# A change to a kernel

A Trainium2 kernel in raw Bass. Each change is traced through the code before it is run; then its result is given, and at the end why.

## The inputs

From the reference program:

~~~python
kernel_name = 'mk_adj_preln_d2_adj_128_7fbbe4'
~~~

The reference program's inputs, by name, type and shape:

~~~text
x: float32 [16, 1024, 128]
adj: float32 [16, 1024, 1024]
nodemask: int32 [16, 1024]
L0_gnn_W0: float32 [128, 128]
L0_gnn_b0: float32 [128]
L0_gnn_W1: float32 [128, 128]
L0_gnn_b1: float32 [128]
L0_gnn_W2: float32 [128, 128]
L0_gnn_b2: float32 [128]
L1_gnn_Wr1: float32 [128, 128]
L1_gnn_Wx1: float32 [128, 128]
L1_gnn_b1: float32 [128]
L1_gnn_g1: float32 [128]
L1_gnn_be1: float32 [128]
L1_gnn_Wr2: float32 [128, 128]
L1_gnn_Wx2: float32 [128, 128]
L1_gnn_b2: float32 [128]
L1_gnn_g2: float32 [128]
L1_gnn_be2: float32 [128]
L1_gnn_Wr3: float32 [128, 128]
L1_gnn_Wx3: float32 [128, 128]
L1_gnn_b3: float32 [128]
L1_gnn_g3: float32 [128]
L1_gnn_be3: float32 [128]
L1_gnn_Wl: float32 [384, 128]
L1_gnn_bl: float32 [128]
~~~

## The kernel

This version passes the check below. Parts that the changes do not touch are left out, as marked.

~~~python
from contextlib import ExitStack
import numpy as np
import concourse.bass as bass
from concourse import mybir
F32 = mybir.dt.float32
F32R = mybir.dt.float32r
F16 = mybir.dt.float16
BF16 = mybir.dt.bfloat16
FP8 = mybir.dt.float8e4
U8 = mybir.dt.uint8
I32 = mybir.dt.int32
ALU = mybir.AluOpType
ACT = mybir.ActivationFunctionType
AXX = mybir.AxisListType.X
G = 16
N = 1024
D = 128
NK = 8
# ... lines 19 to 28 left out
def bc(ap, n):
    return ap.unsqueeze(2).to_broadcast([ap.shape[0], ap.shape[1], n])
def blk(k):
    return slice(k * 128, k * 128 + 128)
def half(j):
    return slice(j * 512, j * 512 + 512)
def flat2(t):
    return t[:].rearrange("p k d -> p (k d)")
def over_rows(row):
    return row.unsqueeze(1).to_broadcast([128, NK, 128])
class Scope:
    def __init__(self, nc, ctx, name, bank=None):
        self.nc, self.ctx, self.name, self.bank, self.taken = nc, ctx, name, bank, 0
    def sb(self, name, shape, dt=F32):
        return self.ctx.enter_context(self.nc.sbuf_tensor(f"{self.name}_{name}", shape, dt))
    def ps(self, name, shape, dt=F32):
        return self.ctx.enter_context(self.nc.psum_tensor(f"{self.name}_{name}", shape, dt))
    def sems(self, names):
        names = names.split()
        if self.bank is None:
            return {n: self.ctx.enter_context(self.nc.semaphore(f"{self.name}_{n}")) for n in names}
        first, self.taken = self.taken, self.taken + len(names)
        assert self.taken <= len(self.bank)
        return dict(zip(names, self.bank[first:]))
# ... lines 53 to 67 left out
def build(nc, A):
    with ExitStack() as top:
        def sb(name, shape, dt=F32):
            return top.enter_context(nc.sbuf_tensor(name, shape, dt))
        C = {}
        C["ident"] = sb("ident", [128, 128])
# ... lines 74 to 80 left out
        C["mf"] = sb("mf", [128, 128])
# ... lines 82 to 84 left out
        S = {}
        for n in ("x1", "z1", "z2", "ag1", "ag2"):
# ... lines 87 to 97 left out
        C["W"] = sb("W", [128, 12, 128])
        C["rows"] = sb("rows", [128, 10, 128])
        C["cols"] = sb("cols", [128, 6])
        C["rdeg"] = sb("rdeg", [128, G, NK])
        C["rho"] = sb("rho", [128, G, NK])
        C["mf2"] = sb("mf2", [128, G * NK])
# ... lines 104 to 109 left out
        C["part"] = [C["adj"][2 + g // NK][:, g % NK, :] for g in range(G)]
        layer1_third(nc, A, C, S)
        final(nc, A, C, S)
def setup(nc, A, C):
    with ExitStack() as ctx:
        P = Scope(nc, ctx, "s", C["bank"][1])
        S = P.sems("mask ident low upper mine fills")
# ... lines 117 to 121 left out
        def pool(e):
            e.memset(C["ident"][:], 0.0).then_inc(S["fills"], 1)
            e.memset(t[:, 0, :], 0.0).then_inc(S["fills"], 1)
            e.wait_ge(S["fills"], 1)
            e.affine_select(out=C["ident"][:], in_=C["ident"][:], compare_op=ALU.not_equal, fill=1.0, base=0,
                            pattern=[[-1, 128]], channel_multiplier=1).then_inc(S["ident"], 1)
# ... lines 128 to 130 left out
            e.wait_ge(S["ident"], 1)
            e.wait_ge(S["low"], 1)
            e.tensor_tensor(t[:, 1, :], t[:, 0, :], C["ident"][:], ALU.add).then_inc(S["upper"], 1)
        def dve(e):
# ... lines 135 to 141 left out
            e.tensor_copy(C["mf"][:], mi[:]).then_inc(S["mine"], 1)
            e.wait_ge(S["mine"], 2)
            e.tensor_scalar(C["mv"][:], C["mf"][:], 0.0, None, ALU.not_equal)
            e.memset(C["two1"][:, 1:2], 1.0)
            e.memset(C["zero1"][:, 1:2], 1.0)
            e.wait_ge(S["ident"], 1)
            e.tensor_copy(C["ident8"][:], C["ident"][:], saturate=False)
# ... lines 149 to 154 left out
def weights(nc, A, C):
    with ExitStack() as ctx:
        P = Scope(nc, ctx, "w")
        S = P.sems("loads")
        def sp(e):
            e.dma_start(C["W"][:], A["W"]).then_inc(S["loads"], 16)
            e.dma_start(C["rows"][:], A["rows"].partition_broadcast(128)).then_inc(S["loads"], 16)
            e.dma_start(C["cols"][:], A["cols"]).then_inc(S["loads"], 16)
            e.wait_ge(S["loads"], 48)
        def dve(e):
            e.memset(C["onesf"][:], 1.0)
            e.tensor_tensor(C["mf2"][:], C["mf"][:], C["mf"][:], ALU.mult)
        run(nc, dve=dve, sp=sp)
def col8(t, g):
    return t[:, g * NK:g * NK + NK]
class DilationPlan:
    def __init__(self, out):
        self.out, self.pend, self.signs = out, [], []
        self.fills, self.filled, self.rows = [(k, i, h) for k in range(NK) for i in range(Q) for h in range(2)], 0, 0
# ... lines 174 to 200 left out
    def rowload(self):
        self.out.append(("row", self.rows))
        self.signs.append(("sign", self.rows))
        self.rows += 1
# ... lines 205 to 302 left out
def layer0(nc, A, C, S):
    with ExitStack() as ctx:
        P = Scope(nc, ctx, "a", C["bank"][0])
        E = P.sems("w xl xld xs tln relu ph hr sq cl nrm rn vn tnh nh nl cos ew agg ev tpost xadd "
                   "bst bag lnsd lnrs lnr " + " ".join(f"adj{i}{k}" for i in range(2) for k in range(NK)))
        T = P.sems("ats0 ats1 at af0 af1 af2 sign low au x ct ru vr sd v8 wd av b1 rw tr kp kps0 kps1")
        W, rows = P.sb("W", [128, 3, 128]), P.sb("rows", [128, 3, 128])
# ... lines 310 to 317 left out
        acc = [P.ps(f"acc{i}", [128, 512]) for i in range(2)]
        cos = [P.ps(f"cos{i}", [128, 512]) for i in range(2)]
        pp = P.ps("pp", [128, NK, 128])
        lnst, lnmv = P.sb("lnst", [128, NK, 6]), P.sb("lnmv", [128, NK, 2])
        lnsd, lnrs = P.sb("lnsd", [128, NK]), P.sb("lnrs", [128, NK])
        ss, s2, s3, rn = (P.sb(n, [128, NK]) for n in ("rnss", "rns2", "rns3", "rnrn"))
# ... lines 324 to 339 left out
        Dp = P.ps("D", [128, 2, 512])
# ... lines 341 to 351 left out
        def sp(e):
            clear(e, C["bank"][1])
            e.dma_start(W[:], A["W"][:, 0:3, :]).then_inc(E["w"], 16)
            e.dma_start(rows[:], A["rows"][0:3, :].partition_broadcast(128)).then_inc(E["w"], 16)
            for kind, *a in plan:
                if kind == "adjload":
# ... lines 358 to 360 left out
                    e.dma_start(adj[g % 2][:, k, :], A["adjT"][g, blk(k), :]).then_inc(E[f"adj{g % 2}{k}"], 16)
                elif kind == "lnload":
# ... lines 363 to 365 left out
                    e.dma_start(flat2(tmp), A["x"][g]).then_inc(E["xl"], 16)
                elif kind == "xfirst":
                    e.dma_start(flat2(xt), A["x"][a[0]]).then_inc(E["xld"], 16)
                elif kind == "xload":
# ... lines 370 to 374 left out
                    e.dma_start(flat2(xt), A["x"][g]).then_inc(E["xld"], 16)
                elif kind == "postb":
                    g = UNITS[a[0]][0]
                    e.wait_ge(E["xadd"], g + 1)
                    e.dma_start(S["x1"][g], flat2(xt)).then_inc(E["xs"], 16)
                elif kind == "fill":
# ... lines 381 to 384 left out
                    e.dma_start(ats[h][:], A["adjT"][quad * Q + i][half(h), blk(k)].rearrange(
                        "(q p) n -> p q n", p=128)).then_inc(T[f"ats{h}"], 16)
                elif kind == "row":
# ... lines 388 to 391 left out
                    e.dma_start(af[r % 3][:], A["adj"][n // NK * Q + i, blk(n % NK), half(j)]).then_inc(
# ... lines 393 to 400 left out
        def pool(e):
            for kind, *a in plan:
                if kind == "fill":
# ... lines 404 to 408 left out
                    e.tensor_scalar(AT[i][:, 4 * h:4 * h + 4, blk(k)].bitcast(U8), ats[h][:], 0.0, ONE8,
                                    ALU.is_gt, ALU.mult).then_inc(T["at"], 1)
        def pe(e):
            def transposes(src, done):
                for k in range(NK):
                    t = e.transpose(pp[:, k, :], src(k), C["ident"][:])
# ... lines 415 to 417 left out
            for kind, *a in plan:
# ... lines 419 to 426 left out
                elif kind == "ha":
# ... lines 428 to 436 left out
                    for k in range(NK):
                        t = e.matmul(pp[:, k, :], hT[g % 2][:, blk(k)], W[:, i, :], start=True, stop=True)
# ... lines 439 to 443 left out
                elif kind == "posta":
# ... lines 445 to 447 left out
                    transposes(lambda k: hT[UNITS[u][0] % 2][:, blk(k)], E["tpost"])
                elif kind == "cos":
# ... lines 450 to 456 left out
                    e.matmul(cos[j][:], n[:, blk(k)], n[:, half(j)], start=True, stop=False)
                    e.matmul(cos[j][:], n[:, blk(k)], m[:, half(j)], start=False, stop=False)
                    e.matmul(cos[j][:], m[:, blk(k)], n[:, half(j)], start=False, stop=True).then_inc(E["cos"], 1)
# ... lines 460 to 467 left out
                elif kind == "first":
# ... lines 469 to 477 left out
                    for q in others:
                        e.matmul(rank(i)[:, 132:134], AT[i][:, q, blk(k)], (C["two1"] if q < k else C["zero1"])[:],
                                 start=(q == others[0]), stop=(q == others[-1]))
                    count(i, AT[i][:, k, blk(k)])
# ... lines 482 to 489 left out
                elif kind == "wide":
# ... lines 491 to 501 left out
                    for q in range(4 * j, 4 * j + 4):
                        t = e.matmul(Dp[:, j, q * 128 - j * 512:512],
                                     Sd[i][K % 2][:] if q == k else AT[i][:, q, blk(k)],
                                     C["UL"][:, 0:512 - (q * 128 - j * 512)], start=(q == 4 * j),
                                     stop=(q == 4 * j + 3), skip_group_check=True)
                    t.then_inc(T["wd"], 1)
                elif kind == "mask":
                    m, = a
                    quad, i, q = m // 32, m % 32 // NK, m % NK
                    for j in range(2):
# ... lines 512 to 516 left out
                        for b in range(4):
                            t = e.matmul(Dp[:, j, blk(b)], R[i][:, 4 * j + b, blk(q)], C["ident8"][:],
                                         start=True, stop=True)
                        t.then_inc(T["tr"], 1)
        def act(e):
            for kind, *a in plan:
# ... lines 523 to 526 left out
                elif kind == "lnc":
# ... lines 528 to 531 left out
                    e.activation(hT[g % 2][:], flat2(pp), ACT.Relu).then_inc(E["relu"], 1)
                elif kind == "hb":
# ... lines 534 to 536 left out
                    for k in range(NK):
                        t = e.activation(tmp[:, k, :], H[:, k, :], ACT.Square, accum_out=ss[:, k:k + 1])
                    t.then_inc(E["sq"], 1)
                elif kind == "hc":
                    u, = a
                    e.wait_ge(E["cl"], u + 1)
                    e.activation(s3[:], s2[:], ACT.Sqrt).then_inc(E["nrm"], 1)
                elif kind == "hf":
# ... lines 545 to 548 left out
                    e.activation(nh[u % 2][:], flat2(pp), ACT.Copy).then_inc(E["nh"], 1)
                elif kind == "evac":
                    u, j = a
                    e.wait_ge(E["agg"], 16 * u + 15 + j)
                    e.activation(hT[u % 2][:, half(j)], acc[j][:],
                                 ACT.Relu if UNITS[u][1] < 2 else ACT.Copy).then_inc(E["ev"], 1)
# ... lines 555 to 562 left out
                elif kind == "rule":
                    n, r = a
                    e.wait_ge(T["ru"], ticks(n, r) + (10 if r == 0 else 9))
                    for i in range(Q):
                        e.activation(vr[:, i, :], rank(i)[:, 0:128], ACT.Abs, bias=sm["b2"][:, i:i + 1],
                                     scale=sm["sc"][:, i:i + 1]).then_inc(T["vr"], 1)
                elif kind == "wide":
# ... lines 570 to 576 left out
                    e.activation(v[c % 3][:], Dp[:, j, :], ACT.Abs,
                                 bias=b1[:, i:i + 1] if j else sm["b"][:, i:i + 1],
                                 scale=sm["sc"][:, i:i + 1]).then_inc(T["av"], 1)
                    if j == 0:
                        if n:
                            e.wait_ge(T["av"], 8 * (n - 1) + 2 * i + 2)
                        e.activation(b1[:, i:i + 1], Dp[:, 0, 511:512], ACT.Identity, bias=sm["b"][:, i:i + 1],
                                     scale=sm["sc"][:, i:i + 1]).then_inc(T["b1"], 1)
        def dve(e):
# ... lines 586 to 588 left out
            for kind, *a in plan:
# ... lines 590 to 613 left out
                elif kind == "hb":
# ... lines 615 to 620 left out
                    e.tensor_tensor(Hr[u % 2][:], pp[:], over_rows(rows[:, UNITS[u][1], :]), ALU.add).then_inc(E["hr"], 1)
                elif kind == "hc":
                    u, = a
                    e.wait_ge(E["sq"], u + 1)
                    e.tensor_scalar(s2[:], ss[:], 1e-24, None, ALU.max).then_inc(E["cl"], 1)
                elif kind == "hd":
                    u, = a
                    e.wait_ge(E["nrm"], u + 1)
                    e.reciprocal(rn[:], s3[:]).then_inc(E["rn"], 1)
                    e.wait_ge(E["rn"], u + 1)
                    e.tensor_tensor(tmp[:], Hr[u % 2][:], bc(rn[:], 128), ALU.mult).then_inc(E["vn"], 1)
                elif kind == "ho":
                    u, = a
                    e.wait_ge(E["nh"], u + 1)
                    e.tensor_tensor(nl[u % 2][:], flat2(pp), nh[u % 2][:].bitcast(F32), ALU.subtract).then_inc(E["nl"], 1)
# ... lines 636 to 648 left out
                elif kind == "start":
# ... lines 650 to 655 left out
                    if k:
                        e.tensor_tensor(AT[i][:, 0:k, blk(k)], AT[i][:, 0:k, blk(k)], R[i][:, 0:k, blk(k)],
# ... lines 658 to 661 left out
                    e.scalar_tensor_tensor(Au[:], ab[:, blk(k)], 0.0, C["tri"][:], ALU.max, ALU.mult,
                                           saturate=False).then_inc(T["au"], 1)
                    e.wait_ge(T["au"], Q * n + i + 1)
                    e.scalar_tensor_tensor(X[i][:], AT[i][:, k, blk(k)], 2.0, Au[:], ALU.mult, ALU.subtract,
# ... lines 666 to 703 left out
                elif kind == "check":
                    n, = a
                    rr = round_of(n, ROUNDS[n % NK] - 1)
                    for i in range(Q):
# ... lines 708 to 712 left out
                        e.scalar_tensor_tensor(v8[:], Sd[i][0][:], 1.0, Sd[i][1][:], ALU.mult, ALU.not_equal,
                                               accum_out=C["flags"][:, c:c + 1], saturate=False).then_inc(T["v8"], 1)
# ... lines 715 to 723 left out
                elif kind == "mask":
# ... lines 725 to 728 left out
                    for j in range(2):
                        e.wait_ge(T["tr"], 2 * m + j + 1)
# ... lines 731 to 733 left out
def changed(nc, C):
    with ExitStack() as ctx:
        P = Scope(nc, ctx, "n")
        S = P.sems("sums total")
        r, ones, ps = P.sb("r", [128, 1]), P.sb("ones", [128, 128]), P.ps("ps", [128, 1])
        def pe(e):
            e.wait_ge(S["sums"], 1)
            e.matmul(ps[:], ones[:], r[:], start=True, stop=True).then_inc(S["total"], 1)
        def dve(e):
            e.memset(ones[:], 1.0)
            e.tensor_reduce(r[:], C["flags"][:], AXX, ALU.add).then_inc(S["sums"], 1)
            e.wait_ge(S["total"], 1)
            e.tensor_copy(C["flag"][:], ps[:])
        run(nc, pe=pe, dve=dve)
    return nc.values_load(C["flag"][0:1, 0:1], min_val=0, max_val=128 * 128 * 128)
def dilate_all(nc, A, C, S):
    with ExitStack() as ctx:
        P = Scope(nc, ctx, "g", C["bank"][1])
        E = P.sems("load at sign low x rank rule vr sd wd av b1 row tr kp")
        mi, mf, mv = P.sb("mi", [128, NK], I32), P.sb("mf", [128, NK]), P.sb("mv", [128, NK])
# ... lines 754 to 760 left out
        Dp = P.ps("D", [128, 2, 512])
# ... lines 762 to 785 left out
        def ranks(e):
            e.activation(vr[:], Dp[:, 0, 0:128], ACT.Abs, bias=sm["b2"][:, 0:1],
                         scale=sm["sc"][:, 0:1]).then_inc(E["vr"], 1)
# ... lines 789 to 791 left out
        with nc.Fori(0, G) as g:
            def graph(t):
                return t[bass.ds(g, 1)]
            def prepare(k):
                def sp(e):
                    if k == 0:
                        e.dma_start(mi[:], A["mask"][:, bass.ds(g * NK, NK)]).then_inc(E["load"], 16)
                    e.dma_start(ats[:], graph(A["adjT"]).rearrange("o n m -> (o n) m")[:, blk(k)].rearrange(
                        "(q p) n -> p q n", p=128)).then_inc(E["load"], 16)
                    e.dma_start(af[:], graph(A["adj"]).rearrange("o n m -> (o n) m")[blk(k), :]).then_inc(E["load"], 16)
                    e.wait_ge(E["load"], 48 if k == 0 else 32)
                def pool(e):
                    e.wait_ge(E["load"], 48 if k == 0 else 32)
                    e.tensor_scalar(AT[:, :, blk(k)].bitcast(U8), ats[:], 0.0, ONE8, ALU.is_gt,
# ... lines 806 to 809 left out
                def dve(e):
                    if k == 0:
                        e.wait_ge(E["load"], 48)
                        e.tensor_copy(mf[:], mi[:]).then_inc(E["low"], 1)
                        e.wait_ge(E["low"], 1)
                        e.tensor_scalar(mv[:], mf[:], 0.0, None, ALU.not_equal)
                stage(act=act, dve=dve, pool=pool, sp=sp)
            def start(k):
                others = [q for q in range(NK) if q != k]
                def pe(e):
                    e.wait_ge(E["low"], 1)
                    for q in others:
                        e.matmul(Dp[:, 0, 132:134], AT[:, q, blk(k)], (C["two1"] if q < k else C["zero1"])[:],
                                 start=(q == others[0]), stop=(q == others[-1]))
                    e.matmul(Dp[:, 0, 0:129], AT[:, k, blk(k)], C["U2"][:, 0:129], start=True,
# ... lines 825 to 829 left out
                def dve(e):
                    if k:
                        e.tensor_tensor(AT[:, 0:k, blk(k)], AT[:, 0:k, blk(k)], R[:, 0:k, blk(k)], ALU.is_gt,
                                        saturate=False)
                    e.scalar_tensor_tensor(Au[:], Ab[:, blk(k)], 0.0, C["tri"][:], ALU.max, ALU.mult,
                                           saturate=False).then_inc(E["low"], 1)
                    e.wait_ge(E["low"], 1)
                    e.scalar_tensor_tensor(X[:], AT[:, k, blk(k)], 2.0, Au[:], ALU.mult, ALU.subtract,
# ... lines 838 to 855 left out
            def wide(k):
                def pe(e):
                    for j in range(2):
                        for q in range(4 * j, 4 * j + 4):
                            t = e.matmul(Dp[:, j, q * 128 - j * 512:512], Sd[:] if q == k else AT[:, q, blk(k)],
                                         C["UL"][:, 0:512 - (q * 128 - j * 512)], start=(q == 4 * j),
                                         stop=(q == 4 * j + 3), skip_group_check=True)
                        t.then_inc(E["wd"], 1)
                def act(e):
                    e.wait_ge(E["wd"], 1)
                    e.activation(b1[:], Dp[:, 0, 511:512], ACT.Identity, bias=sm["b"][:, 0:1],
                                 scale=sm["sc"][:, 0:1]).then_inc(E["b1"], 1)
                    e.activation(v[:, half(0)], Dp[:, 0, :], ACT.Abs, bias=sm["b"][:, 0:1],
                                 scale=sm["sc"][:, 0:1]).then_inc(E["av"], 1)
                    e.wait_ge(E["wd"], 2)
                    e.wait_ge(E["b1"], 1)
                    e.activation(v[:, half(1)], Dp[:, 1, :], ACT.Abs, bias=b1[:, 0:1],
                                 scale=sm["sc"][:, 0:1]).then_inc(E["av"], 1)
                def dve(e):
                    for j in range(2):
                        e.wait_ge(E["av"], j + 1)
                        e.scalar_tensor_tensor(R[:, k, half(j)], v[:, half(j)], sm["sf"][:, 0:1], Ab[:, half(j)],
                                               ALU.not_equal, ALU.is_lt, saturate=False).then_inc(E["row"], 1)
                stage(pe=pe, act=act, dve=dve)
            def mask(q):
                def pe(e):
                    for j in range(2):
                        for b in range(4):
                            t = e.matmul(Dp[:, j, blk(b)], R[:, 4 * j + b, blk(q)], C["ident8"][:], start=True, stop=True)
                        t.then_inc(E["tr"], 1)
                def dve(e):
                    for j in range(2):
                        e.wait_ge(E["tr"], j + 1)
                        e.scalar_tensor_tensor(kp[:, half(j)], Dp[:, j, :], 0.5, R[:, q, half(j)], ALU.is_lt,
                                               ALU.is_gt, saturate=False).then_inc(E["kp"], 1)
                def sp(e):
                    e.wait_ge(E["kp"], 2)
                    e.dma_start(graph(S["keep"])[:, q].rearrange("o p n -> (o p) n"),
                                kp[:].bitcast(U8)).then_inc(E["load"], 16)
                    e.wait_ge(E["load"], 16)
                stage(pe=pe, dve=dve, sp=sp)
            for k in range(NK):
                prepare(k)
                start(k)
                with nc.Fori(0, 127):
                    again(k)
                wide(k)
            for q in range(NK):
                mask(q)
def adj_rows(A, g):
    return A["adjT"][g].rearrange("(k p) n -> p k n", p=128)
# ... lines 907 to 913 stand in the diff
            e.wait_ge(E["f_tb"], 1)
            e.matmul(pv[:], tb[:], C["W"][:, w, :], start=True, stop=True).then_inc(E["f_pv"], 1)
    def act(e):
        e.wait_ge(E["f_ag"], 1)
        e.activation(sd[:], ag[:, 1:2], ACT.Sqrt, bias=C["eps"][:, 0:1]).then_inc(E["f_sd"], 1)
    def dve(e, stats_done, count):
        e.wait_ge(stats_done, count)
        e.bn_aggr(ag[:], stats[:].rearrange("p a b -> p (a b)")).then_inc(E["f_ag"], 1)
        e.wait_ge(E["f_sd"], 1)
        e.reciprocal(rs[:], sd[:]).then_inc(E["f_rs"], 1)
        e.wait_ge(E["f_rs"], 1)
        e.tensor_tensor(s, rs[:], C["cols"][:, 2 * (l - 1):2 * l - 1], ALU.mult).then_inc(E["f_s"], 1)
        e.wait_ge(E["f_s"], 1)
        e.tensor_tensor(ms[:], ag[:, 0:1], s, ALU.mult).then_inc(E["f_ms"], 1)
        e.wait_ge(E["f_ms"], 1)
        e.tensor_tensor(t, C["cols"][:, 2 * l - 1:2 * l], ms[:], ALU.subtract).then_inc(E["f_t"], 1)
        if l < 3:
            e.wait_ge(E["f_t"], 1)
            e.tensor_scalar(tb[:], C["onesf"][:], t, None, ALU.mult).then_inc(E["f_tb"], 1)
            e.wait_ge(E["f_pv"], 1)
            e.tensor_copy(C["rows"][:, 6, :], pv[:])
            e.tensor_scalar(C["W"][:, w, :], C["W"][:, w, :], s, None, ALU.mult)
    return pe, act, dve
def layer1_first(nc, A, C, S):
    with ExitStack() as ctx:
        P = Scope(nc, ctx, "b", C["bank"][1])
        E = P.sems("x0 x1 kp0 kp1 " + " ".join(f"adj{s}{c}" for s in range(3) for c in range(4))
                   + " bst bag lnsd lnrs lnr hr mk ds ag ev th hT tz zt bs zst0 zst1 a1st dgp dgm dgr dgc"
                   " pr1 pr2 c f sq cl nrm rn rm zr")
        adj = C["adj"]
        kp = [P.sb(f"kp{i}", [128, NK, N], FP8) for i in range(2)]
        x = [P.sb(f"x{i}", [128, NK, 128]) for i in range(2)]
        h = [P.sb(f"h{i}", [128, NK, 128]) for i in range(2)]
        o = [P.sb(f"o{i}", [128, NK, 128]) for i in range(2)]
        z = [P.sb(f"z{i}", [128, NK, 128]) for i in range(2)]
        zT = [P.sb(f"zT{i}", [128, N]) for i in range(2)]
        hT, aT, a1 = P.sb("hT", [128, N]), P.sb("aT", [128, N]), P.sb("a1", [128, N])
        dsum = [P.sb(f"dsum{i}", [128, N]) for i in range(2)]
        dg = P.sb("dg", [128, NK])
        lnst, lnmv = P.sb("lnst", [128, NK, 6]), P.sb("lnmv", [128, NK, 2])
        lnsd, lnrs = P.sb("lnsd", [128, NK]), P.sb("lnrs", [128, NK])
        ss, s2, s3, rn, rm = (P.sb(n, [128, NK]) for n in ("rnss", "rns2", "rns3", "rnrn", "rm"))
        stats = P.sb("stats", [128, 2 * G, 6])
        acc = [P.ps(f"acc{i}", [128, 512]) for i in range(2)]
        p1, p2 = P.ps("p1", [128, NK, 128]), P.ps("p2", [128, NK, 128])
        dp = P.ps("dp", [128, NK])
# ... lines 960 to 964 left out
        def sp(e):
            def load(n):
                if n > 1:
                    e.wait_ge(E["hr"], n - 1)
                e.dma_start(flat2(x[n % 2]), S["x1"][ORDER[n]]).then_inc(E[f"x{n % 2}"], 16)
# ... lines 970 to 984 left out
            for n in range(1, G + 1):
                m = n - 1
                e.wait_ge(E["zt"], m + 1)
                e.dma_start(S["z1"][ORDER[m]], zT[m % 2][:]).then_inc(E[f"zst{m % 2}"], 16)
# ... lines 989 to 995 left out
        def pe(e):
# ... lines 997 to 1006 left out
            for n in range(G + 1):
                if n < G:
# ... lines 1009 to 1012 left out
                    for k in range(NK):
                        t = e.transpose(p1[:, k, :], h[n % 2][:, k, :], C["ident"][:])
                    t.then_inc(E["th"], 1)
                if n:
                    m = n - 1
                    e.wait_ge(E["zr"], m + 1)
                    e.wait_ge(E["c"], m + 1)
                    for k in range(NK):
                        t = e.transpose(p2[:, k, :], z[m % 2][:, k, :], C["ident"][:])
                    t.then_inc(E["tz"], 1)
                    agg(m, z[m % 2], use_z(m))
                if n < G:
# ... lines 1025 to 1027 left out
                    for k in range(NK):
                        t = e.matmul(dp[:, k:k + 1], dsum[n % 2][:, blk(k)], C["onesf"][:, 0:1], start=True, stop=True)
# ... lines 1030 to 1032 left out
                    for k in range(NK):
                        t = e.matmul(p1[:, k, :], aT[:, blk(k)], C["W"][:, 3, :], start=True, stop=True)
                    t.then_inc(E["pr1"], 1)
                    if n:
                        e.wait_ge(E["zt"], n)
                    for k in range(NK):
                        t = e.matmul(p2[:, k, :], hT[:, blk(k)], C["W"][:, 4, :], start=True, stop=True)
                    t.then_inc(E["pr2"], 1)
            fold_pe(e)
        def act(e):
# ... lines 1043 to 1050 left out
            for n in range(G + 1):
                if n < G:
                    if n:
                        e.wait_ge(E["pr1"], n)
                    for j in range(2):
                        e.wait_ge(E["ag"], 2 * use_h(n) + j + 1)
                        e.activation(aT[:, half(j)], acc[j][:], ACT.Copy).then_inc(E["ev"], 1)
                    e.wait_ge(E["th"], n + 1)
                    if n:
                        e.wait_ge(E["pr2"], n)
                    e.activation(hT[:], flat2(p1), ACT.Copy).then_inc(E["hT"], 1)
                if n + 1 < G:
                    ln(n + 1)
                if n:
                    m = n - 1
                    e.wait_ge(E["tz"], m + 1)
                    if m > 1:
                        e.wait_ge(E["bs"], 2 * (m - 1))
                        e.wait_ge(E[f"zst{m % 2}"], 16 * (m // 2))
                    e.activation(zT[m % 2][:], flat2(p2), ACT.Copy).then_inc(E["zt"], 1)
                    if m:
                        e.wait_ge(E["a1st"], 16 * m)
                    for j in range(2):
                        e.wait_ge(E["ag"], 2 * use_z(m) + j + 1)
                        e.activation(a1[:, half(j)], acc[j][:], ACT.Copy).then_inc(E["ev"], 1)
                if n < G:
                    if n > 1:
                        e.wait_ge(E["ag"], 2 * use_z(n - 2) + 2)
                    for k in range(NK):
                        e.wait_ge(E["f"], 8 * n + k + 1)
                        t = e.activation(z[n % 2][:, k, :], o[n % 2][:, k, :], ACT.Square, accum_out=ss[:, k:k + 1])
                    t.then_inc(E["sq"], 1)
                    e.wait_ge(E["cl"], n + 1)
                    e.activation(s3[:], s2[:], ACT.Sqrt).then_inc(E["nrm"], 1)
                    e.wait_ge(E["rm"], n + 1)
                    for k in range(NK):
                        t = e.activation(z[n % 2][:, k, :], o[n % 2][:, k, :], ACT.Relu, scale=rm[:, k:k + 1])
                    t.then_inc(E["zr"], 1)
            fold_act(e)
        def dve(e):
# ... lines 1091 to 1111 left out
            for n in range(G + 1):
                if n + 1 < G:
                    prep(n + 1)
                if n:
                    m = n - 1
                    e.wait_ge(E["zt"], m + 1)
                    for j in range(2):
                        e.bn_stats(stats[:, 2 * m + j, :], zT[m % 2][:, half(j)]).then_inc(E["bs"], 1)
                if n < G:
# ... lines 1121 to 1128 left out
                    e.tensor_tensor(C["rho"][:, g, :], dp[:], C["rdeg"][:, g, :], ALU.mult).then_inc(E["dgc"], 1)
                    e.wait_ge(E["pr2"], n + 1)
                    if n > 1:
                        e.wait_ge(E["zr"], n - 1)
                    e.tensor_tensor(o[n % 2][:], p2[:], over_rows(C["rows"][:, 3, :]), ALU.add).then_inc(E["c"], 1)
                    e.wait_ge(E["pr1"], n + 1)
                    e.wait_ge(E["c"], n + 1)
                    for k in range(NK):
                        e.scalar_tensor_tensor(o[n % 2][:, k, :], p1[:, k, :], C["rdeg"][:, g, k:k + 1],
                                               o[n % 2][:, k, :], ALU.mult, ALU.add).then_inc(E["f"], 1)
                    e.wait_ge(E["sq"], n + 1)
                    e.tensor_scalar(s2[:], ss[:], 1e-24, None, ALU.max).then_inc(E["cl"], 1)
                    e.wait_ge(E["nrm"], n + 1)
                    if n:
                        e.wait_ge(E["zr"], n)
                    e.reciprocal(rn[:], s3[:]).then_inc(E["rn"], 1)
                    e.wait_ge(E["rn"], n + 1)
                    e.tensor_tensor(rm[:], rn[:], col8(C["mf"], g), ALU.mult).then_inc(E["rm"], 1)
            fold_dve(e, E["bs"], 2 * G)
# ... lines 1148 to 1159 left out
def layer1_second(nc, A, C, S):
    with ExitStack() as ctx:
        P = Scope(nc, ctx, "c2", C["bank"][0])
        E = P.sems("zi0 zi1 zi2 ai0 ai1 ai2 kp0 kp1 kp2 " + " ".join(f"adj{s}{c}" for s in range(3) for c in range(4))
                   + " na mkd mkp ag ev tz zt bs zst0 zst1 a2st0 a2st1 pr1 pr2 c f f2 sq cl nrm rn rm zr")
# ... lines 1165 to 1168 left out
        zT = [P.sb(f"zT{i}", [128, N]) for i in range(2)]
        zi = [P.sb(f"zi{i}", [128, N]) for i in range(3)]
        ai = [P.sb(f"ai{i}", [128, N]) for i in range(3)]
        a2 = [P.sb(f"a2{i}", [128, N]) for i in range(2)]
        ss, s2, s3, rn, rm = (P.sb(n, [128, NK]) for n in ("rnss", "rns2", "rns3", "rnrn", "rm"))
        stats = P.sb("stats", [128, 2 * G, 6])
        acc = [P.ps(f"acc{i}", [128, 512]) for i in range(2)]
        p1, p2 = P.ps("p1", [128, NK, 128]), P.ps("p2", [128, NK, 128])
# ... lines 1177 to 1182 left out
        def sp(e):
            def load(p):
                s, g = slot(p), graph(p)
                if p > 2:
                    e.wait_ge(E["pr2"], p - 2)
                e.dma_start(zi[s][:], S["z1"][g]).then_inc(E[f"zi{s}"], 16)
                if p > 2:
                    e.wait_ge(E["pr1"], p - 2)
# ... lines 1191 to 1203 left out
            for p in range(G + 1):
                if p:
                    m = p - 1
                    e.wait_ge(E["zt"], m + 1)
                    e.dma_start(S["z2"][graph(m)], zT[m % 2][:]).then_inc(E[f"zst{m % 2}"], 16)
# ... lines 1209 to 1215 left out
        def pe(e):
            for p in range(G + 1):
                m = p - 1
                if p:
                    e.wait_ge(E["zr"], m + 1)
                    e.wait_ge(E["c"], m + 1)
                    for k in range(NK):
                        t = e.transpose(p2[:, k, :], z[m % 2][:, k, :], C["ident"][:])
                    t.then_inc(E["tz"], 1)
                if p < G:
# ... lines 1226 to 1228 left out
                    for k in range(NK):
                        t = e.matmul(p1[:, k, :], ai[slot(p)][:, blk(k)], C["W"][:, 5, :], start=True, stop=True)
                    t.then_inc(E["pr1"], 1)
                    e.wait_ge(E["na"], p + 1)
                    if p:
                        e.wait_ge(E["zt"], p)
                    for k in range(NK):
                        t = e.matmul(p2[:, k, :], zi[slot(p)][:, blk(k)], C["W"][:, 6, :], start=True, stop=True)
                    t.then_inc(E["pr2"], 1)
# ... lines 1238 to 1250 left out
        def act(e):
            def norm(p):
                e.wait_ge(E[f"zi{slot(p)}"], 16 * (p // 3 + 1))
                e.activation(zi[slot(p)][:], zi[slot(p)][:], ACT.Identity, bias=C["t"][:, 0:1],
                             scale=C["s"][:, 0:1]).then_inc(E["na"], 1)
            norm(0)
            for p in range(G + 1):
                m = p - 1
                if p:
                    e.wait_ge(E["tz"], m + 1)
                    if m > 1:
                        e.wait_ge(E["bs"], 2 * (m - 1))
                        e.wait_ge(E[f"zst{m % 2}"], 16 * (m // 2))
                    e.activation(zT[m % 2][:], flat2(p2), ACT.Copy).then_inc(E["zt"], 1)
                if p < G:
                    if p > 1:
                        e.wait_ge(E["ag"], 2 * (p - 1))
                    for k in range(NK):
                        e.wait_ge(E["f2"], 8 * p + k + 1)
                        t = e.activation(z[p % 2][:, k, :], o[p % 2][:, k, :], ACT.Square, accum_out=ss[:, k:k + 1])
                    t.then_inc(E["sq"], 1)
                    e.wait_ge(E["cl"], p + 1)
                    e.activation(s3[:], s2[:], ACT.Sqrt).then_inc(E["nrm"], 1)
                    e.wait_ge(E["rm"], p + 1)
                    for k in range(NK):
                        t = e.activation(z[p % 2][:, k, :], o[p % 2][:, k, :], ACT.Relu, scale=rm[:, k:k + 1])
                    t.then_inc(E["zr"], 1)
                for j in range(2):
# ... lines 1279 to 1284 left out
                    if p:
                        e.activation(a2[m % 2][:, half(j)], acc[j][:], ACT.Copy).then_inc(E["ev"], 1)
            fold_act(e)
        def dve(e):
            for p in range(G + 1):
                m = p - 1
                if p:
                    e.wait_ge(E["zt"], m + 1)
                    for j in range(2):
                        e.bn_stats(stats[:, 2 * m + j, :], zT[m % 2][:, half(j)]).then_inc(E["bs"], 1)
                if p < G:
                    g, ob = graph(p), o[p % 2]
                    e.wait_ge(E["pr2"], p + 1)
                    if p > 1:
                        e.wait_ge(E["zr"], p - 1)
                    e.tensor_tensor(ob[:], p2[:], over_rows(C["rows"][:, 4, :]), ALU.add).then_inc(E["c"], 1)
                    e.wait_ge(E["pr1"], p + 1)
                    e.wait_ge(E["c"], p + 1)
                    for k in range(NK):
                        e.scalar_tensor_tensor(ob[:, k, :], p1[:, k, :], C["rdeg"][:, g, k:k + 1], ob[:, k, :],
                                               ALU.mult, ALU.add).then_inc(E["f"], 1)
                    for k in range(NK):
                        e.wait_ge(E["f"], 8 * p + k + 1)
                        e.scalar_tensor_tensor(ob[:, k, :], C["rows"][:, 6, :], C["rho"][:, g, k:k + 1], ob[:, k, :],
                                               ALU.mult, ALU.add).then_inc(E["f2"], 1)
                    e.wait_ge(E["sq"], p + 1)
                    e.tensor_scalar(s2[:], ss[:], 1e-24, None, ALU.max).then_inc(E["cl"], 1)
                    e.wait_ge(E["nrm"], p + 1)
                    if p:
                        e.wait_ge(E["zr"], p)
                    e.reciprocal(rn[:], s3[:]).then_inc(E["rn"], 1)
                    e.wait_ge(E["rn"], p + 1)
                    e.tensor_tensor(rm[:], rn[:], col8(C["mf"], g), ALU.mult).then_inc(E["rm"], 1)
                    if p > 2:
                        s = slot(p)
                        e.wait_ge(E[f"kp{s}"], 16 * (p // 3))
                        for q in range(HALF):
                            if q % 2 == 0:
                                e.wait_ge(E[f"adj{s}{q // 2}"], 16 * (p // 3))
                            e.tensor_tensor(adj[s][:, q, :], adj[s][:, q, :], kp[s][:, q, :], ALU.mult).then_inc(E["mkd"], 1)
            fold_dve(e, E["bs"], 2 * G)
        def pool(e):
            for p in range(3, G):
                s = slot(p)
                e.wait_ge(E[f"kp{s}"], 16 * (p // 3))
                for q in range(HALF, NK):
                    if q % 2 == 0:
                        e.wait_ge(E[f"adj{s}{q // 2}"], 16 * (p // 3))
                    e.tensor_tensor(adj[s][:, q, :], adj[s][:, q, :], kp[s][:, q, :], ALU.mult).then_inc(E["mkp"], 1)
        run(nc, pe, act, dve, pool, sp)
# ... lines 1335 to 1353 stand in the diff
                s, i = n % 3, n % 2
                if n == 2:
                    clear(e, C["bank"][0])
                if n > 2:
                    e.wait_ge(E["py"], n - 2)
                e.dma_start(zi[s][:], S["z2"][n]).then_inc(E[f"zi{s}"], 16)
                e.dma_start(ai[s][:], S["ag2"][n]).then_inc(E[f"ai{s}"], 16)
                if n > 1:
                    e.wait_ge(E["py"], n - 1)
# ... lines 1363 to 1384 stand in the diff
                    e.wait_ge(E["f"], 8 * n)
# ... lines 1386 to 1429 stand in the diff
            def moments(m):
# ... lines 1431 to 1461 stand in the diff
            def norm(n):
                e.wait_ge(E[f"zi{n % 3}"], 16 * (n // 3 + 1))
                e.tensor_scalar(zi[n % 3][:], zi[n % 3][:], C["s"][:, 1:2], C["t"][:, 1:2], ALU.mult,
                                ALU.add).then_inc(E["nz"], 1)
                e.wait_ge(E[f"yi{n % 2}"], 16 * (n // 2 + 1))
                e.tensor_scalar(yi[n % 2][:], yi[n % 2][:], C["s"][:, 0:1], C["t"][:, 0:1], ALU.mult,
                                ALU.add).then_inc(E["ny"], 1)
            norm(0)
# ... lines 1470 to 1483 stand in the diff
        P = Scope(nc, ctx, "f", C["bank"][0])
        E = P.sems("h p add out")
        pp = [P.ps(f"p{i}", [128, NK, 128]) for i in range(4)]
        def sp(e):
            for g in range(G):
                e.wait_ge(E["add"], g + 1)
                e.dma_start(A["out"][g], C["part"][g]).then_inc(E["out"], 16)
            e.wait_ge(E["out"], 16 * G)
        def pe(e):
            for g in range(G):
                e.wait_ge(E["h"], g + 1)
                if g > 3:
                    e.wait_ge(E["add"], g - 3)
                for k in range(NK):
                    t = e.matmul(pp[g % 4][:, k, :], C["z3"][g][:, blk(k)], C["W"][:, 11, :], start=True, stop=True)
                t.then_inc(E["p"], 1)
        def act(e):
            for g in range(G):
                e.activation(C["z3"][g], C["z3"][g], ACT.Identity, bias=C["t"][:, 2:3],
                             scale=C["s"][:, 2:3]).then_inc(E["h"], 1)
        def dve(e):
            for g in range(G):
                e.wait_ge(E["p"], g + 1)
                for k in range(NK):
                    t = e.scalar_tensor_tensor(C["part"][g][:, blk(k)], pp[g % 4][:, k, :],
                                               C["mf2"][:, g * NK + k:g * NK + k + 1], C["part"][g][:, blk(k)],
                                               ALU.mult, ALU.add)
                t.then_inc(E["add"], 1)
        run(nc, pe=pe, act=act, dve=dve, sp=sp)
def kernel(**inputs):
    import concourse.bacc as bacc
    from concourse.bass_utils import run_bass_kernel_spmd as run
    I = {k: np.asarray(v) for k, v in inputs.items()}
    adj = np.ascontiguousarray(I["adj"])
    arrays = {
        "x": np.ascontiguousarray(I["x"].reshape(G, NK, 128, D).transpose(0, 2, 1, 3).reshape(G, 128, N)),
        "adj": adj,
        "adjT": np.ascontiguousarray(adj.transpose(0, 2, 1)),
        "mask": np.ascontiguousarray(I["nodemask"].reshape(G, NK, 128).transpose(2, 0, 1).reshape(128, G * NK)),
    }
    wl = I["L1_gnn_Wl"]
    W = [I["L0_gnn_W0"], I["L0_gnn_W1"], I["L0_gnn_W2"], I["L1_gnn_Wr1"], I["L1_gnn_Wx1"], I["L1_gnn_Wr2"],
         I["L1_gnn_Wx2"], I["L1_gnn_Wr3"], I["L1_gnn_Wx3"], wl[0:128], wl[128:256], wl[256:384]]
    arrays["W"] = np.ascontiguousarray(np.stack(W, 1))
    z = np.zeros(128, np.float32)
    arrays["rows"] = np.ascontiguousarray(np.stack([
# ... lines 1530 to 1543 left out
~~~

## The check

Each version is built for the chip and then run in the instruction-level simulator with its race detector on. The run must end, and the outputs must be finite and agree with the reference within bounds. A version can fail by a data race, a semaphore race, a deadlock, NaN or inf, wrong values, a read of memory that it has not written, or a refusal by the build. The simulator fills memory that was never written with NaN and refuses most reads of bytes that still belong to an earlier tile. The race detector takes semaphore waits and drains, with what follows from them, as order. Queue order serves between TensorE's matmuls and transposes, except in the row-tile case below; on another engine it does not order a compute instruction's write after an earlier compute instruction's read, whatever the distance. It also counts as data races, when nothing orders them, two engines on one PSUM bank and 32-partition quadrant, reads included; two matmuls from different row tiles of one tiling mode into one bank and quadrant; and two Pool instructions in which different Q7 cores both read or both write the same 16 partitions, the cores being counted from each operand's start partition. A wait on an engine's compute instruction covers its earlier compute instructions. Most reads of SBUF or PSUM bytes last written under another tensor's name are refused, padding included.

## Change 1, to the kernel above

~~~diff
--- before.py
+++ after.py
@@ -907,7 +907,7 @@
 def fold(P, C, stats, l):
     E = P.sems("f_ag f_sd f_rs f_s f_ms f_t f_tb f_pv")
     ag, sd, rs, ms = P.sb("ag", [128, 2]), P.sb("bsd", [128, 1]), P.sb("brs", [128, 1]), P.sb("bms", [128, 1])
-    tb, pv = P.sb("btb", [128, 128]), P.ps("pv", [128, 128])
+    tb, pv = (P.sb("btb", [128, 128]), P.ps("pv", [128, 128])) if l < 3 else (None, None)
     s, t, w = C["s"][:, l - 1:l], C["t"][:, l - 1:l], 3 + 2 * l
     def pe(e):
         if l < 3:
@@ -1335,19 +1335,20 @@
 def layer1_third(nc, A, C, S):
     with ExitStack() as ctx:
         P = Scope(nc, ctx, "c3", C["bank"][1])
-        E = P.sems("zi0 zi1 zi2 ai0 ai1 ai2 yi0 yi1 xi0 xi1 nz ny tz zt bs pr1 pr2 py c f f2 sq cl nrm rn rm zr yy"
-                   " pb px part")
+        E = P.sems("zi0 zi1 zi2 ai0 ai1 ai2 yi0 yi1 xi0 xi1 nz ny tz zt bs pr1 pr2 py c f sq cl nrm rn rm zr"
+                   " pb tb px out kbias krow ones tr rho")
         zT, part = C["z3"], [p.rearrange("p (k d) -> p k d", d=128) for p in C["part"]]
         o = [P.sb(f"o{i}", [128, NK, 128]) for i in range(2)]
         z = [P.sb(f"z{i}", [128, NK, 128]) for i in range(2)]
-        yy = P.sb("yy", [128, NK, 128])
+        tb = P.sb("tb", [128, NK, 128])
         yi = [P.sb(f"yi{i}", [128, N]) for i in range(2)]
-        xi = [P.sb(f"xi{i}", [128, NK, 128]) for i in range(2)]
         zi = [P.sb(f"zi{i}", [128, N]) for i in range(3)]
         ai = [P.sb(f"ai{i}", [128, N]) for i in range(3)]
+        rhoT = [P.sb(f"rhoT{i}", [NK + 1, 128]) for i in range(2)]
+        krow = P.sb("krow", [NK + 1, NK, 128])
         ss, s2, s3, rn, rm = (P.sb(n, [128, NK]) for n in ("rnss", "rns2", "rns3", "rnrn", "rm"))
         stats = P.sb("stats", [128, 2 * G, 6])
-        p1, p2, py = (P.ps(n, [128, NK, 128]) for n in ("p1", "p2", "py"))
+        p1, p2, py, pt = (P.ps(n, [128, NK, 128]) for n in ("p1", "p2", "py", "pt"))
         fold_pe, fold_act, fold_dve = fold(P, C, stats, 3)
         def sp(e):
             for n in range(G):
@@ -1363,22 +1364,35 @@
                 e.dma_start(yi[i][:], S["z1"][n]).then_inc(E[f"yi{i}"], 16)
                 if n > 1:
                     e.wait_ge(E["px"], n - 1)
-                e.dma_start(flat2(xi[i]), S["x1"][n]).then_inc(E[f"xi{i}"], 16)
+                e.dma_start(C["part"][n], S["x1"][n]).then_inc(E[f"xi{i}"], 16)
         def pe(e):
             def turn(m):
                 e.wait_ge(E["zr"], m + 1)
+                e.wait_ge(E["rho"], min(m + 3, G))
                 for k in range(NK):
-                    t = e.transpose(p2[:, k, :], z[m % 2][:, k, :], C["ident"][:])
+                    t = e.transpose(pt[:, k, :], z[m % 2][:, k, :], C["ident"][:])
                 t.then_inc(E["tz"], 1)
+            def turn_rho(n):
+                if n > 2:
+                    e.wait_ge(E["zt"], n - 2)
+                elif n:
+                    e.wait_ge(E["rho"], n)
+                e.transpose(pt[0:NK, 0, :], C["rho"][:, n, :], C["ident"][:]).then_inc(E["tr"], 1)
+            turn_rho(0)
             for n in range(G):
                 s = n % 3
+                e.wait_ge(E["rho"], n + 1)
+                e.wait_ge(E["krow"], 1)
+                if n:
+                    e.wait_ge(E["c"], n)
+                for j in range(2):
+                    e.matmul(p2[:, 4 * j:4 * j + 4, :].rearrange("p k d -> p (k d)"), rhoT[n % 2][:],
+                             krow[:, 4 * j:4 * j + 4, :].rearrange("p k d -> p (k d)"), start=True, stop=False,
+                             skip_group_check=True)
                 e.wait_ge(E["nz"], n + 1)
-                if n == 1:
-                    e.wait_ge(E["c"], 1)
-                elif n > 1:
-                    e.wait_ge(E["zt"], n - 1)
                 for k in range(NK):
-                    t = e.matmul(p2[:, k, :], zi[s][:, blk(k)], C["W"][:, 8, :], start=True, stop=True)
+                    t = e.matmul(p2[:, k, :], zi[s][:, blk(k)], C["W"][:, 8, :], start=False, stop=True,
+                                 skip_group_check=True)
                 t.then_inc(E["pr2"], 1)
                 e.wait_ge(E[f"ai{s}"], 16 * (n // 3 + 1))
                 if n:
@@ -1386,44 +1400,53 @@
                 for k in range(NK):
                     t = e.matmul(p1[:, k, :], ai[s][:, blk(k)], C["W"][:, 7, :], start=True, stop=True)
                 t.then_inc(E["pr1"], 1)
-                if n:
-                    e.wait_ge(E["c"], n + 1)
-                    turn(n - 1)
+                if n + 1 < G:
+                    turn_rho(n + 1)
                 e.wait_ge(E["ny"], n + 1)
                 if n:
-                    e.wait_ge(E["yy"], n)
+                    e.wait_ge(E["out"], n)
                 for k in range(NK):
                     e.matmul(py[:, k, :], yi[n % 2][:, blk(k)], C["W"][:, 9, :], start=True, stop=False,
                              skip_group_check=True)
                     t = e.matmul(py[:, k, :], zi[s][:, blk(k)], C["W"][:, 10, :], start=False, stop=True,
                                  skip_group_check=True)
                 t.then_inc(E["py"], 1)
+                if n:
+                    turn(n - 1)
             turn(G - 1)
             fold_pe(e)
         def act(e):
             def turn(m):
                 e.wait_ge(E["tz"], m + 1)
-                e.activation(zT[m], flat2(p2), ACT.Copy).then_inc(E["zt"], 1)
+                e.activation(zT[m], flat2(pt), ACT.Copy).then_inc(E["zt"], 1)
+            def rho(n):
+                e.wait_ge(E["tr"], n + 1)
+                if n == 0:
+                    e.wait_ge(E["ones"], 1)
+                if n > 1:
+                    e.wait_ge(E["pr2"], n - 1)
+                e.activation(rhoT[n % 2][0:NK, :], pt[0:NK, 0, :], ACT.Copy).then_inc(E["rho"], 1)
+            rho(0)
             for n in range(G):
                 zb, ob = z[n % 2], o[n % 2]
+                e.wait_ge(E["pr2"], n + 1)
+                e.activation(flat2(ob), flat2(p2), ACT.Copy).then_inc(E["c"], 1)
+                if n + 1 < G:
+                    rho(n + 1)
+                if n > 1:
+                    e.wait_ge(E["tz"], n - 1)
+                for k in range(NK):
+                    e.wait_ge(E["f"], 8 * n + k + 1)
+                    t = e.activation(zb[:, k, :], ob[:, k, :], ACT.Square, accum_out=ss[:, k:k + 1])
+                t.then_inc(E["sq"], 1)
                 if n:
                     turn(n - 1)
-                for k in range(NK):
-                    e.wait_ge(E["f2"], 8 * n + k + 1)
-                    t = e.activation(zb[:, k, :], ob[:, k, :], ACT.Square, accum_out=ss[:, k:k + 1])
-                t.then_inc(E["sq"], 1)
                 e.wait_ge(E["cl"], n + 1)
                 e.activation(s3[:], s2[:], ACT.Sqrt).then_inc(E["nrm"], 1)
                 e.wait_ge(E["rm"], n + 1)
                 for k in range(NK):
                     t = e.activation(zb[:, k, :], ob[:, k, :], ACT.Relu, scale=rm[:, k:k + 1])
                 t.then_inc(E["zr"], 1)
-                e.wait_ge(E["py"], n + 1)
-                if n:
-                    e.wait_ge(E["part"], n)
-                for k in range(NK):
-                    t = e.activation(yy[:, k, :], py[:, k, :], ACT.Copy, scale=C["mf2"][:, n * NK + k:n * NK + k + 1])
-                t.then_inc(E["yy"], 1)
             turn(G - 1)
             fold_act(e)
         def dve(e):
@@ -1431,31 +1454,37 @@
                 e.wait_ge(E["zt"], m + 1)
                 for j in range(2):
                     e.bn_stats(stats[:, 2 * m + j, :], zT[m][:, half(j)]).then_inc(E["bs"], 1)
+            for i in range(2):
+                t = e.memset(rhoT[i][:], 1.0)
+            t.then_inc(E["ones"], 1)
+            e.tensor_copy(krow[:], C["rows"][0:NK + 1, 5, :].unsqueeze(1).to_broadcast([NK + 1, NK, 128])).then_inc(
+                E["kbias"], 1)
+            e.wait_ge(E["kbias"], 1)
+            e.tensor_tensor(krow[0:NK], C["rows"][0:NK, 6, :].unsqueeze(1).to_broadcast([NK, NK, 128]),
+                            bc(C["ident"][0:NK, 0:NK], 128), ALU.mult).then_inc(E["krow"], 1)
             for n in range(G):
                 ob = o[n % 2]
-                e.wait_ge(E["pr2"], n + 1)
-                if n > 1:
-                    e.wait_ge(E["zr"], n - 1)
-                e.tensor_tensor(ob[:], p2[:], over_rows(C["rows"][:, 5, :]), ALU.add).then_inc(E["c"], 1)
                 e.wait_ge(E["pr1"], n + 1)
                 e.wait_ge(E["c"], n + 1)
                 for k in range(NK):
                     e.scalar_tensor_tensor(ob[:, k, :], p1[:, k, :], C["rdeg"][:, n, k:k + 1], ob[:, k, :],
                                            ALU.mult, ALU.add).then_inc(E["f"], 1)
-                for k in range(NK):
-                    e.wait_ge(E["f"], 8 * n + k + 1)
-                    e.scalar_tensor_tensor(ob[:, k, :], C["rows"][:, 6, :], C["rho"][:, n, k:k + 1], ob[:, k, :],
-                                           ALU.mult, ALU.add).then_inc(E["f2"], 1)
+                e.wait_ge(E["sq"], n + 1)
+                e.tensor_scalar(s2[:], ss[:], 1e-24, None, ALU.max).then_inc(E["cl"], 1)
                 if n:
                     moments(n - 1)
-                e.wait_ge(E["sq"], n + 1)
-                e.tensor_scalar(s2[:], ss[:], 1e-24, None, ALU.max).then_inc(E["cl"], 1)
                 e.wait_ge(E["nrm"], n + 1)
                 if n:
                     e.wait_ge(E["zr"], n)
                 e.reciprocal(rn[:], s3[:]).then_inc(E["rn"], 1)
                 e.wait_ge(E["rn"], n + 1)
                 e.tensor_tensor(rm[:], rn[:], col8(C["mf"], n), ALU.mult).then_inc(E["rm"], 1)
+                e.wait_ge(E["py"], n + 1)
+                e.wait_ge(E["px"], n + 1)
+                for k in range(NK):
+                    t = e.scalar_tensor_tensor(part[n][:, k, :], py[:, k, :], C["mf2"][:, n * NK + k:n * NK + k + 1],
+                                               part[n][:, k, :], ALU.mult, ALU.add)
+                t.then_inc(E["out"], 1)
             moments(G - 1)
             fold_dve(e, E["bs"], 2 * G)
         def pool(e):
@@ -1470,14 +1499,13 @@
             for n in range(G):
                 if n + 1 < G:
                     norm(n + 1)
-                e.tensor_tensor(part[n], over_rows(C["rows"][:, 9, :]), bc(col8(C["mf"], n), 128),
-                                ALU.mult).then_inc(E["pb"], 1)
-                e.wait_ge(E["pb"], n + 1)
+                if n:
+                    e.wait_ge(E["px"], n)
+                e.tensor_tensor(tb[:], over_rows(C["rows"][:, 9, :]), bc(col8(C["mf"], n), 128),
+                                ALU.mult).then_inc(E["tb"], 1)
+                e.wait_ge(E["tb"], n + 1)
                 e.wait_ge(E[f"xi{n % 2}"], 16 * (n // 2 + 1))
-                e.tensor_tensor(part[n], part[n], xi[n % 2][:], ALU.add).then_inc(E["px"], 1)
-                e.wait_ge(E["px"], n + 1)
-                e.wait_ge(E["yy"], n + 1)
-                e.tensor_tensor(part[n], part[n], yy[:], ALU.add).then_inc(E["part"], 1)
+                e.tensor_tensor(part[n], part[n], tb[:], ALU.add).then_inc(E["px"], 1)
         run(nc, pe, act, dve, pool, sp)
 def final(nc, A, C, S):
     with ExitStack() as ctx:
~~~

### Trace

1. Hunks in order.
 - `fold`: `tb, pv` become `None` when `l` is 3.
 - `layer1_third` allocations: semaphores `f2 yy part` leave and `tb out kbias krow ones tr rho` arrive. Buffers `yy` and `xi` leave; `tb`, `rhoT0/1` [9,128], `krow` [9,8,128] and PSUM `pt` arrive.
 - sp: `x1[n]` is loaded into `C["part"][n]`.
 - pe: turns go through `pt`; new `turn_rho`; `p2` opens with a K=9 matmul per bank; `turn(n-1)` moves to the end of the trip.
 - act: new `rho` and a copy of `p2` into `o`; the `yy` block is gone and `turn` comes after `sq`.
 - dve: builds `rhoT` ones and `krow`; the bias add and the `f2` loop are gone; `moments` comes after `cl`; it folds `py` into `part`.
 - pool: `tb` plus loaded `part`, one add.

2. Space and names. PSUM: `p1, p2, py, pt` at 4096 B each make 16384 B, all eight banks. That fits only because `pv` is gone. The uses of `tb` and `pv` in `fold` stand under `if l < 3`. SBUF per partition loses 4096 + 8192 + 512 and gains 4096 + 1024 + 4096, so it shrinks. Semaphores: 35 plus fold's 8 is 43. `layer1_first` takes 56 from the same bank, so the assert holds. No printed line of `layer1_third` still uses `yy`, `f2`, `part` as a semaphore, or `xi` as a buffer; `pb` is merely idle.

3. Algebra of `p2`. `rhoT[k',p]` is `rho[p,n,k']` and row 8 is 1.0. `krow[k',k,d]` is `rows6[d]*ident[k',k]` for k' below 8, and row 8 is `rows5[d]`. The product is `rows5[d] + rho[p,n,k]*rows6[d]`, the sum of the two removed DVE terms. Row 6 is the same on each partition, since `tb` in `fold` broadcasts `t` along columns. Shapes: lhsT [9,128], rhs [9,512], output [128,512], one bank. All start at partition 0 and are F32.

4. Accumulation bits. Is a partial sum lost? The K=9 matmul with `start=True` covers all 512 columns and sets their bits; the Trainium skill's PSUM page says a matmul without first_mm adds where the bit is set. The four `start=False` matmuls per bank then add. No further start occurs in that bank before `c`. Both matmul kinds sit at row 0, one with 9 rows and one with 128, so they are not two row tiles of one mode; queue order serves.

5. First writers of `rhoT` and `krow`. DVE memsets both `rhoT`, then raises `ones`. ACT waits `ones` at `rho(0)`, before any write to them; `rho(1)` follows that wait on ACT. PE reads after `rho >= n+1`, so row 8 is covered transitively. `krow`: copy, `kbias`, overwrite of rows 0 to 7, `krow`; PE waits `krow >= 1`. No unwritten row remains.

6. Reuse of `rhoT`. `rho(2)` writes slot 0 after `pr2 >= 1`, which follows trip 0's K=9 matmuls; `rho(15)` waits `pr2 >= 14`, i.e. trip 13. Correct.

7. Reuse of `pt`, the busiest place. Writers on PE: rho0, rho1 (trip 0), rho2 then turn0 (trip 1), rho3 then turn1 (trip 2), and so on.
 - rho1 waits `rho >= 1`; rho2 waits `rho >= 2`.
 - turn0 waits `rho >= 3`, so ACT has read rho2.
 - rho3 waits `zt >= 1`, so ACT has read turn0. In the middle, rho9 at trip 8 waits `zt >= 7`, the read of turn6, the last turn issued.
 - At trip 15 no `turn_rho` runs. Does turn14 overwrite turn13 unread? It waits `zr >= 15`, and ACT trip 14 runs `turn(13)` before that `zr`; a wait covers earlier ACT work. turn15 waits `zr >= 16`, after ACT's `turn(14)`.
 No access overlaps on the bank.

8. Does ACT's new write into `o[n % 2]` race with its own Relu reads of trip n-2? ACT queue order does not order that write after the read. The DVE's old `zr >= n-1` wait is removed. At n=2, ACT waits `pr2 >= 3`. PE issues those matmuls after trip 1's `turn(0)`, which waited `zr >= 1`. So the chain Relu 0, `zr`, PE, `pr2` orders it. At n=15, PE trip 14 ends with `turn(13)` waiting `zr >= 14`. DVE's accesses of trip n-2 precede `f`, which ACT awaited. Closed by `turn(n - 1)` at the end of the trip.

9. `z` and small tiles. Square into `zb` waits `tz >= n-1`, the transposes of trip n-2. Relu over Square is ordered through `sq`, `cl`. `ss` is rewritten after `cl`, `s3` after `rm`, `s2` after `nrm`. DVE's `rn` and `rm` are rewritten after `zr >= n`, which itself followed `rm`. All hold.

10. `p1, p2, py` reuse. `p2` waits `c >= n`, ACT's copy of trip n-1. `p1` waits `f >= 8n`. `py` waits `out >= n`, raised by the last of DVE's eight reads. One PSUM input per DVE instruction, so the operands are legal.

11. `part[n]`. The DMA lands, pool waits `xi{n % 2} >= 16*(n//2+1)`, adds `tb` in place, raises `px`; DVE waits `px >= n+1` and `py >= n+1`. Load n waits `px >= n-1`, so one load at most is outstanding per `xi` semaphore. `tb` is rewritten after `px >= n`. Value: `rows9*mf + x1 + py*mf2`, the old sum. The lines that make `adj` are left out, but `final` already moves `part` to the output by DMA from SP, and each `part[n]` is its own row of those tiles.

12. Deadlock. ACT trip n: `pr2 n+1`, then `tr n+2` from PE `turn_rho(n+1)`, needing `zt n-1` from ACT trip n-1: past. Then `f` (DVE, needs `pr1`, `c`), `sq`, then `tz n`. PE reaches `turn(n-1)` after `py`, which needs `out n` from DVE trip n-1: past once ACT n-1 and `px n` are done. It also needs `rho n+2`, already raised by ACT in this trip. At n=15 `min(m + 3, G)` gives 16, the total. DVE raises `cl` before `moments(n-1)`, which waits `zt n`; ACT raises that before it needs `cl`. Pool `px n+1` needs loads n+1 only; SP's load n+1 waits `py n-1` and `py n`, from trips n-2 and n-1, whose `px` needs loads up to n. No cycle.

13. Weighing. No fault was found. The riskiest new access is ACT's copy into `o[n % 2]` over its own earlier reads, closed through `e.wait_ge(E["zr"], m + 1)` in PE's `turn` and then `pr2`. The remaining doubt is the builder's handling of the K=9 matmul beside K=128 ones in one bank. The forecast is a pass.

Verdict before the run: it passes the check (chance of passing: 86 in 100).

### Result

The version passed the check. It also gave the right result on a Trainium2 chip.

## Why change 1 passed

A near version deadlocked:

~~~text
DeadlockException: Deadlock detected!
simulate(): machine quiescent with 12 timeline(s) still parked — deadlock:
  Core 0: PE waits for ACT, ACT waits for PE.
  The program has branches, so an instruction said to be still to come may never run.
  Core 0: PE is stuck at I-35492 (Matmult, kernel.py:1380): bank1_13 (Sem189) is 0 and must be >= 1. ACT I-36343 (Activation, kernel.py:1421) would add 1, but comes 10 instructions after I-36324, where ACT is stuck; 15 more instructions would add to it.
[cut]
~~~

From that version to this one:

~~~diff
--- before.py
+++ after.py
@@ -1374,6 +1374,6 @@
                 t.then_inc(E["tz"], 1)
             def turn_rho(n):
-                if n > 1:
-                    e.wait_ge(E["zt"], n - 1)
+                if n > 2:
+                    e.wait_ge(E["zt"], n - 2)
                 elif n:
                     e.wait_ge(E["rho"], n)
@@ -1382,15 +1382,15 @@
             for n in range(G):
                 s = n % 3
-                e.wait_ge(E["nz"], n + 1)
+                e.wait_ge(E["rho"], n + 1)
+                e.wait_ge(E["krow"], 1)
                 if n:
                     e.wait_ge(E["c"], n)
+                for j in range(2):
+                    e.matmul(p2[:, 4 * j:4 * j + 4, :].rearrange("p k d -> p (k d)"), rhoT[n % 2][:],
+                             krow[:, 4 * j:4 * j + 4, :].rearrange("p k d -> p (k d)"), start=True, stop=False,
+                             skip_group_check=True)
+                e.wait_ge(E["nz"], n + 1)
                 for k in range(NK):
-                    e.matmul(p2[:, k, :], zi[s][:, blk(k)], C["W"][:, 8, :], start=True, stop=False,
-                             skip_group_check=True)
-                e.wait_ge(E["rho"], n + 1)
-                e.wait_ge(E["krow"], 1)
-                for j in range(2):
-                    t = e.matmul(p2[:, 4 * j:4 * j + 4, :].rearrange("p k d -> p (k d)"), rhoT[n % 2][:],
-                                 krow[:, 4 * j:4 * j + 4, :].rearrange("p k d -> p (k d)"), start=False, stop=True,
+                    t = e.matmul(p2[:, k, :], zi[s][:, blk(k)], C["W"][:, 8, :], start=False, stop=True,
                                  skip_group_check=True)
                 t.then_inc(E["pr2"], 1)
~~~

The likeliest break was a cycle over `pt`, which now carries both the rho transposes and the `z` transposes.

PE issues `turn_rho(n + 1)` in trip n before that trip's `turn(n - 1)`. `turn_rho(2)` runs in trip 1, when no turn has been issued, so it may wait only for `rho` (`elif n`). `turn_rho(3)` in trip 2 waits `zt >= 1`, which follows `turn(0)`, issued at the end of trip 1. The general wait, `e.wait_ge(E["zt"], n - 2)`, always names a turn already issued.

The near version waited `zt >= n - 1` for n above 1, so `turn_rho(2)` needed `zt >= 1` before PE had issued `turn(0)`. The message fits: in the semaphore list `zt` is index 13, which is `bank1_13`, at 0 and needing 1. The ACT instruction that would add 1 is `turn(0)`'s copy. ACT was likely parked at `rho(2)`, waiting for `tr >= 3` from the same blocked transpose.

The weaker wait is still enough for the buffer: each turn waits `min(m + 3, G)` on `rho`, and at `turn_rho(n)` the last turn issued is n-3, whose read is `zt` n-2.

The rule is in-order issue on each queue, taken from the code and borne out by the message.

The trace in hindsight. Steps 7 and 12 decided it: step 7 listed the PE order on `pt` and found that each `zt` wait names a turn already issued, and step 12 closed the cycle with "needing `zt n-1` from ACT trip n-1: past". The recounts hold: 35 semaphores plus 8 is 43, and 56 in `layer1_first`; `rho9` waits `zt >= 7`; `rho(15)` waits `pr2 >= 14`. Step 13's doubt about the K=9 matmul beside the K=128 ones is settled by the build, the simulator and the chip run. Step 11 names left-out lines, those that make `adj`, but rests on `final`; step 2's space claim uses only the printed allocations.

To carry over. When a change makes two kinds of PE transposes share one PSUM tile, write out their issue order for the first trips and check that each wait for an evacuation names a transpose issued earlier on that queue, yet late enough to cover the last unread data.
